# A change to a kernel

A Trainium2 kernel in raw Bass. Each change is traced through the code before it is run; then its result is given, and at the end why.

## The inputs

From the reference program:

~~~python
kernel_name = 'mk_pixart_resid_d1_seqx_r2_b1ee68'
~~~

The reference program's inputs, by name, type and shape:

~~~text
x: float32 [4, 1024, 512]
ctx_1024: float32 [4, 64, 512]
condB_tau: float32 [4]
fside_BxS2_0: float32 [4, 64]
L0_xcond_Wq: float32 [512, 512]
L0_xcond_bq: float32 [512]
L0_xcond_Wk: float32 [512, 512]
L0_xcond_bk: float32 [512]
L0_xcond_Wv: float32 [512, 512]
L0_xcond_bv: float32 [512]
L0_xcond_Wo: float32 [512, 512]
L0_xcond_bo: float32 [512]
L0_ffn_gate_w: float32 [8, 512]
L0_ffn_up_w: float32 [8, 512, 512]
L0_ffn_up_b: float32 [8, 512]
L0_ffn_down_w: float32 [8, 512, 512]
L0_ffn_down_b: float32 [8, 512]
L0_ffn_sh_up_w: float32 [512, 512]
L0_ffn_sh_up_b: float32 [512]
L0_ffn_sh_down_w: float32 [512, 512]
L0_ffn_sh_down_b: float32 [512]
~~~

## The kernel

This version passes the check below. Parts that the changes do not touch are left out, as marked.

~~~python
from contextlib import ExitStack
import numpy as np
import concourse.bass as bass
from concourse import mybir
F32 = mybir.dt.float32
F16 = mybir.dt.float16
BF16 = mybir.dt.bfloat16
I32 = mybir.dt.int32
ALU = mybir.AluOpType
ACT = mybir.ActivationFunctionType
AX = mybir.AxisListType
P = 128
B, S, D, H, SK = 4, 1024, 512, 16, 64
DK = D // H
KB = D // P
TOKENS = B * S
TILES = TOKENS // P
TB = S // P
PAIRS = H // 2
QUADS = H // 4
VW = 2 * DK + 2
E = 8
PLACES = E + 1
TOPK = 2
SB = 2 * P
SLOTS = (TOKENS * TOPK + E * (SB - 1)) // SB
PADS = (SLOTS * SB - TOKENS * TOPK) // P
WSCALE = 16.0
EPS = 1e-5
EARLY = 4
META = 24
ROW = D + META
XROW = 2 * D
HI, LO = 0, 1
PRODUCTS = ((HI, HI), (HI, LO), (LO, HI))
def build_program(nc, x, ctxT, tau, delta, wqT, wkT, wvT, woT, bq, bk, bv, bo,
                  gateT, ffn_w, up_b, down_b, out):
    ctx = ExitStack()
    with ctx:
        def sb(name, shape, dt=F32):
            return ctx.enter_context(nc.sbuf_tensor(name, shape, dt))
        def sem(name):
            return ctx.enter_context(nc.semaphore(name))
        xrows = nc.dram_tensor("xrows", [TILES, P, XROW], F32).ap()
        sorted_rows = nc.dram_tensor("sorted_rows", [SLOTS * SB, ROW], F32).ap()
# ... lines 46 to 52 left out
        def cut(tensor, key, words, dt=F32):
# ... lines 54 to 62 left out
        zero_row = keep(ROW)
        logits = keep(TILES * E).rearrange("p (t e) -> p t e", e=E)
        slot_place = keep(SLOTS, I32)
        pad_pos = keep(PADS, I32)
# ... lines 67 to 81 left out
        rden = keep(H)
        ones3 = keep(P // 2, BF16)[0:3, :]
        cuts["att"] = ATT0
        def att(words, dt=F32):
            return cut(arena, "att", words, dt)
        wq = att(KB * D, F16).rearrange("p (h k n) -> p h k n", h=2, k=KB)
        wo = att(KB * D, F16).rearrange("p (h k n) -> p h k n", h=2, k=KB)
        kblk = att(B * QUADS * 4 * SK).rearrange("p (b g n) -> p b g n", b=B, g=QUADS)
        vblk = att(B * PAIRS * VW, F16).rearrange("p (h b r n) -> p h b r n", h=2, b=B, r=PAIRS)
        delta3 = att(B * SK // 2, BF16)[0:3, :].rearrange("p (b n) -> p b n", b=B)
        bo_b = att(D)
        shb_b = att(D)
        xT = att(2 * KB * S // 2, F16).rearrange("p (h k t) -> p h k t", h=2, k=KB)
        qT = att(2 * KB * 4 * P).rearrange("p (i k t) -> p i k t", i=2, k=KB)
        xin = att(2 * D).rearrange("p (i n) -> p i n", i=2)
        xn1 = att(2 * D).rearrange("p (i n) -> p i n", i=2)
        xhl = att(2 * D, F16).rearrange("p (i h n) -> p i h n", i=2, h=2)
        x_first = arena[:, cuts["att"]:cuts["att"] + TB * D].rearrange("p (t n) -> p t n", t=TB)
        prob = att(2 * H * SK).rearrange("p (i n) -> p i n", i=2)
        phl = att(2 * H * SK, F16).rearrange("p (i h n) -> p i h n", i=2, h=2)
        assert TB * D <= 4 * H * SK
        pT = att(H * SK, F16).rearrange("p (h r t) -> p h r t", h=2, r=PAIRS)
        xres = att(2 * D).rearrange("p (i n) -> p i n", i=2)
        att_o = att(D)
        ohl = att(D, F16).rearrange("p (h n) -> p h n", h=2)
        oT = att(D, F16).rearrange("p (h k t) -> p h k t", h=2, k=KB)
        xrow = att(2 * XROW).rearrange("p (i n) -> p i n", i=2)
        xn2 = att(D)
        nT = att(D, F16).rearrange("p (h k t) -> p h k t", h=2, k=KB)
        wstage = att(2 * D).rearrange("p (i n) -> p i n", i=2)
        assert cuts["att"] <= ARENA, cuts["att"]
# ... lines 113 to 123 left out
        v_f = pro(B * D).rearrange("p (b r n) -> p b r n", b=B, r=PAIRS)
# ... lines 125 to 134 left out
        assert cuts["pro"] <= ATT0
# ... lines 136 to 141 left out
        cuts["routed"] = cuts["ffn"]
        def routed(words, dt=F32):
            return cut(arena, "routed", words, dt)
        slot_meta = routed(NMETA * 2 * META).rearrange("p (i u n) -> p i u n", i=NMETA, u=2)
        wbias = routed(2 * D).rearrange("p (u n) -> p u n", u=2)
# ... lines 147 to 153 stand in the diff
        estage = ffn(2 * D).rearrange("p (i n) -> p i n", i=2)
        sc_rows = ffn(NROW * RBUF).rearrange("p (i n) -> p i n", i=NROW)
        eT = ffn(2 * D, F16).rearrange("p (i h k t) -> p i h k t", i=2, h=2, k=KB)
# ... lines 157 to 164 left out
        assert cuts["ffn"] <= ARENA, cuts["ffn"]
        def parts(row):
            return row[:, 0:D].bitcast(F16).rearrange("p (h n) -> p h n", h=2)
        psum = ctx.enter_context(nc.psum_tensor("psum", [P, 8, 512], F32))
        scores_ps = psum[:, 0:2, :].rearrange("p a n -> p (a n)")
        probT_ps = psum[:, 2:4, :].rearrange("p a n -> p (a n)").bitcast(F16).rearrange(
            "p (h r t) -> p h r t", h=2, r=PAIRS)
        att_ps = psum[:, 4:6, :].rearrange("p a n -> p (a n)").rearrange("p (r n) -> p r n", r=PAIRS)
        gate_ps = psum[:, 4, VW:VW + E]
        turn_ps = psum[:, 6, :]
        turn16_ps = turn_ps.bitcast(F16).rearrange("p (h k t) -> p h k t", h=2, k=KB)
        proj_ps = psum[:, 7, :]
        first_q_ps = (proj_ps, psum[:, 5, :])
        eturn16_ps = [psum[:, 0 + i, :].bitcast(F16).rearrange("p (h k t) -> p h k t", h=2, k=KB) for i in range(2)]
# ... lines 179 to 181 left out
        sdown_ps = [psum[:, 6 + u, :] for u in range(2)]
        def s2(name):
            return [sem(f"{name}0"), sem(f"{name}1")]
        ident_cleared, id_ready, consts_ready = sem("ident_cleared"), sem("id_ready"), sem("consts_ready")
        tau_loaded = sem("tau_loaded")
        v_loaded, wo_split = sem("v_loaded"), sem("wo_split")
        kv_loaded, q_loaded, small_loaded, o_loaded = (
            sem("kv_loaded"), sem("q_loaded"), sem("small_loaded"), sem("o_loaded"))
        ctx2_ready, k_mm, k_read, kblk_ready, v_mm, v_read = (
            sem("ctx2_ready"), sem("k_mm"), sem("k_read"), sem("kblk_ready"), sem("v_mm"), sem("v_read"))
        vblk_ready, pro_dve, w_scaled, w_hi_ready, w_split, tau_ready, delta_ready, cleared = (
            sem("vblk_ready"), sem("pro_dve"), sem("w_scaled"), sem("w_hi_ready"), sem("w_split"),
            sem("tau_ready"), sem("delta_ready"), sem("cleared"))
        first_loaded = s2("first_loaded")
        first_stats, first_mv, first_log, first_guess, first_steps, first_rstd = (
            sem("first_stats"), sem("first_mv"), sem("first_log"), sem("first_guess"), sem("first_steps"),
            sem("first_rstd"))
        trash_zeroed = sem("trash_zeroed")
        xin_loaded = s2("xin_loaded")
        ln1_stats, ln1_mv, ln1_rstd, ln1_done = sem("ln1_stats"), sem("ln1_mv"), sem("ln1_rstd"), sem("ln1_done")
        ln1_guess, ln1_steps, ln2_guess, ln2_steps, ln1_log, ln2_log = (
            sem("ln1_guess"), sem("ln1_steps"), sem("ln2_guess"), sem("ln2_steps"), sem("ln1_log"), sem("ln2_log"))
        xhi_done, xlo_done, xturn_done, xT_ready = sem("xhi_done"), sem("xlo_done"), sem("xturn_done"), sem("xT_ready")
        q_mm, q_ready = sem("q_mm"), sem("q_ready")
        scores_done, max_done, sub_done, exp_done, plo_done = (
            sem("scores_done"), sem("max_done"), sem("sub_done"), sem("exp_done"), sem("plo_done"))
        pturn_done, pT_ready, att_done, rden_done, norm_done = (
            sem("pturn_done"), sem("pT_ready"), sem("att_done"), sem("rden_done"), sem("norm_done"))
        ohi_done, olo_done, oturn_done, oT_ready, proj_done = (
            sem("ohi_done"), sem("olo_done"), sem("oturn_done"), sem("oT_ready"), sem("proj_done"))
        xres_loaded = s2("xres_loaded")
        xres_biased, x1_done, ln2_stats, ln2_mv, ln2_rstd, ln2_done = (
            sem("xres_biased"), sem("x1_done"), sem("ln2_stats"), sem("ln2_mv"), sem("ln2_rstd"), sem("ln2_done"))
        nhi_done, nlo_done, nturn_done, nT_ready, gate_done, logits_ready = (
            sem("nhi_done"), sem("nlo_done"), sem("nturn_done"), sem("nT_ready"), sem("gate_done"), sem("logits_ready"))
        xrow_stored, xrow_ready = s2("xrow_stored"), sem("xrow_ready")
        wstage_loaded = s2("wstage_loaded")
        wst_hi, wst_split = sem("wst_hi"), sem("wst_split")
        passed = sem("passed")
        def settled(eng):
            eng.sem_inc(passed, 1)
        def tiled(b, c):
            return b * TB + c
# ... lines 225 to 236 left out
        def transposes(eng, dst, src_hi_lo, n):
            for h in range(2):
                for k in range(n):
                    last = eng.transpose(dst[:, h, k, :], src_hi_lo[:, h, k * P:(k + 1) * P], ident)
            return last
        def split_products(eng, dst, lhs, rhs):
            n = 0
            for k in range(KB):
                for a, c in PRODUCTS:
                    last = eng.matmul(dst, lhs(a, k), rhs(c, k), start=(n == 0), stop=(n == 3 * KB - 1))
# ... lines 247 to 250 left out
        with nc.Block() as block:
            @block.sync
            def _(sp):
# ... lines 254 to 289 left out
                            sp.wait_ge(xrow_ready, tiled(b, t))
                            sp.dma_start(xrows[bass.ds(tiled(b, t - 1), 1)].rearrange("o p n -> p (o n)"),
                                         xrow[:, (t - 1) % 2, :]).then_inc(xrow_stored[(t - 1) % 2], 16)
                batches(sp, batch)
                sp.wait_ge(xrow_stored[0], 16 * TILES // 2)
                sp.wait_ge(xrow_stored[1], 16 * TILES // 2)
                sp.wait_ge(trash_zeroed, 16)
            @block.scalar
            def _(act):
                def guess(i, count, mv, root, mv_done, log_done, done):
                    act.wait_ge(mv_done, count)
                    y = root[:, i, 0:1]
                    act.activation(y, mv, ACT.Ln, bias=eps_c).then_inc(log_done, 1)
                    act.wait_ge(log_done, count)
                    act.activation(y, y, ACT.Exp, scale=-0.5).then_inc(done, 1)
# ... lines 305 to 313 left out
                act.dma_start(upb, up_b).then_inc(small_loaded, 16)
                act.dma_start(gate_f, gateT.rearrange("(k p) e -> p k e", p=P)).then_inc(small_loaded, 16)
                act.dma_start(bv_b, bcast_rows(bv, P)).then_inc(small_loaded, 16)
                act.dma_start(bo_b, bcast_rows(bo, P)).then_inc(small_loaded, 16)
                act.dma_start(shb_b, bcast_rows(down_b[0], P)).then_inc(small_loaded, 16)
                act.wait_ge(consts_ready, 5)
                act.dma_start(out[TOKENS:TOKENS + P, :], zero_row[:, 0:D]).then_inc(trash_zeroed, 16)
                act.wait_ge(first_mv, FIRST)
                act.wait_ge(consts_ready, 5)
                act.activation(root0[:, 0, :], mv0[:, :, 1], ACT.Ln, bias=eps_c).then_inc(first_log, 1)
                act.wait_ge(first_log, 1)
                act.activation(root0[:, 0, :], root0[:, 0, :], ACT.Exp, scale=-0.5).then_inc(first_guess, 1)
                def x_hi(m, count):
# ... lines 327 to 330 left out
                    act.activation(xhl[:, m % 2, HI, :], src, ACT.Copy).then_inc(xhi_done, 1)
# ... lines 332 to 343 left out
                def exps(i, count, pt_count=None):
# ... lines 345 to 347 left out
                    act.activation(phl[:, i, HI, :], prob[:, i, :], ACT.Exp)
# ... lines 349 to 356 left out
                for m in range(TB):
                    if m == KB:
                        act.wait_ge(small_loaded, 80)
                        act.activation(gate[:, HI], gate_f, ACT.Copy, scale=WSCALE).then_inc(w_hi_ready, 1)
                        act.wait_ge(q_loaded, 16)
                        act.activation(wq[:, HI], wq_f, ACT.Copy, scale=WSCALE).then_inc(w_hi_ready, 1)
# ... lines 363 to 371 left out
                act.activation(wo[:, HI], wo_f, ACT.Copy, scale=WSCALE)
# ... lines 373 to 376 left out
                def batch(b, first, last):
                    for t in range(TB + 2 * last):
# ... lines 379 to 391 left out
                        if there(first, last, t):
# ... lines 393 to 395 left out
                            w = weights[:, bass.ds(b, 1), t // KB, HI, t % KB, :].rearrange("p o n -> p (o n)")
# ... lines 397 to 419 left out
            def _(pool):
                pool.memset(ident, 0.0).then_inc(ident_cleared, 1)
                pool.wait_ge(ident_cleared, 1)
                pool.affine_select(out=ident, in_=ident, compare_op=ALU.not_equal, fill=1.0, base=0,
                                   pattern=[[-1, P]], channel_multiplier=1).then_inc(id_ready, 1)
                pool.iota(zero_row[:, D:D + 1].bitcast(I32), pattern=[[0, 1]], base=TOKENS,
                          channel_multiplier=1).then_inc(consts_ready, 1)
                def x_lo(m, count):
                    pool.wait_ge(xhi_done, count(1))
                    src = x_first[:, m, :] if m < TB else xn1[:, m % 2, :]
                    pool.tensor_tensor(xhl[:, m % 2, LO, :], src, xhl[:, m % 2, HI, :],
                                       ALU.subtract).then_inc(xlo_done, 1)
                def p_lo(i, count):
                    pool.wait_ge(exp_done, count)
                    pool.tensor_tensor(phl[:, i, LO, :], prob[:, i, :], phl[:, i, HI, :],
                                       ALU.subtract).then_inc(plo_done, 1)
# ... lines 436 to 442 left out
                pool.tensor_tensor(wo[:, LO], wo_f, wo[:, HI], ALU.subtract).then_inc(wo_split, 1)
                def batch(b, first, last):
                    for t in range(TB + last):
                        if there(first, last, t):
                            pool.wait_ge(xres_loaded[t % 2], b * 64 + 16 * (t // 2 + 1))
                            pool.tensor_tensor(xres[:, t % 2, :], xres[:, t % 2, :], bo_b, ALU.add
# ... lines 449 to 451 left out
                        if there(first, last, t - 1):
                            pool.wait_ge(nhi_done, tiled(b, t))
                            hl = xrow[:, (t - 1) % 2, D:].bitcast(F16)
                            pool.tensor_tensor(hl[:, D:], xn2, hl[:, 0:D], ALU.subtract).then_inc(nlo_done, 1)
                            x1 = xrow[:, (t - 1) % 2, 0:D]
                            pool.tensor_tensor(x1, x1, shb_b, ALU.add).then_inc(xrow_ready, 1)
# ... lines 458 to 461 left out
            def _(dve):
                dve.memset(zero_row[:, 0:D], 0.0).then_inc(consts_ready, 1)
                dve.memset(zero_row[:, D + 1:], 0.0).then_inc(consts_ready, 1)
                dve.memset(ones3, 1.0).then_inc(consts_ready, 1)
                dve.memset(eps_c, EPS).then_inc(consts_ready, 1)
# ... lines 467 to 470 left out
                    settled(dve)
                    dve.bn_aggr(mv1[:, m % 2, :], stat1[:, m % 2, :]).then_inc(ln1_mv, 1)
                def newton(dst, count, var, root, i, guess_done, steps_done, done):
                    y, u = root[:, i, 0:1], root[:, i, 1:2]
                    dve.wait_ge(guess_done, count)
                    dve.scalar_tensor_tensor(out=u, in0=var, scalar=EPS, in1=y, op0=ALU.add, op1=ALU.mult
                                             ).then_inc(steps_done, 1)
                    dve.wait_ge(steps_done, count * 2 - 1)
                    dve.tensor_scalar(u, u, y, -0.5, ALU.mult, ALU.mult).then_inc(steps_done, 1)
                    dve.wait_ge(steps_done, count * 2)
                    dve.scalar_tensor_tensor(out=dst, in0=u, scalar=1.5, in1=y, op0=ALU.add, op1=ALU.mult
                                             ).then_inc(done, 1)
                def norm1(m, count, tile):
                    i = m % 2
                    newton(rstd1[:, i:i + 1], count, mv1[:, i, 1:2], root1, i, ln1_guess, ln1_steps, ln1_rstd)
                    dve.wait_ge(ln1_rstd, count)
                    dve.wait_ge(xlo_done, tile - 1)
                    dve.tensor_scalar(xn1[:, i, :], xin[:, i, :], mv1[:, i, 0:1],
                                      rstd1[:, i:i + 1], ALU.subtract, ALU.mult).then_inc(ln1_done, 1)
                def max_sub(i, count, lo_count=None):
# ... lines 491 to 496 left out
                    dve.tensor_tensor(prob[:, i, :].rearrange("p (h k) -> p h k", h=H), s3,
                                      rowmax[:, i, :].unsqueeze(2).to_broadcast([P, H, SK]),
                                      ALU.subtract).then_inc(sub_done, 1)
# ... lines 500 to 512 left out
                dve.scalar_tensor_tensor(out=term, in0=mv0[:, :, 1], scalar=EPS, in1=guess, op0=ALU.add, op1=ALU.mult
                                         ).then_inc(first_steps, 1)
                dve.wait_ge(first_steps, 1)
                dve.tensor_tensor(term, term, guess, ALU.mult).then_inc(first_steps, 1)
                dve.wait_ge(first_steps, 2)
                dve.tensor_scalar(term, term, -0.5, 1.5, ALU.mult, ALU.add).then_inc(first_steps, 1)
                dve.wait_ge(first_steps, 3)
                dve.tensor_tensor(root, term, guess, ALU.mult).then_inc(first_rstd, 1)
                dve.wait_ge(first_rstd, 1)
                for m in range(FIRST):
                    dst = x_first[:, m, :] if m < TB else xn1[:, 0, :]
                    dve.tensor_scalar(dst, first_tile(m), mv0[:, m, 0:1], root[:, m:m + 1], ALU.subtract, ALU.mult
# ... lines 525 to 531 left out
                step(dve.memset(vblk[:, :, :, :, 2 * DK:], 0.0))
                step(dve.memset(vblk[0:SK, HI, :, :, 2 * DK], WSCALE))
                step(dve.memset(vblk[SK:P, HI, :, :, 2 * DK + 1], WSCALE))
                dve.wait_ge(tau_loaded, 64)
                dve.tensor_scalar(tau_k, tau_b, float(DK) ** -0.5, None, ALU.mult).then_inc(tau_ready, 1)
                dve.wait_ge(id_ready, 1)
                step(dve.tensor_scalar(delta_f[0:3], delta_f[0:3], float(DK) ** -0.5, None, ALU.mult))
                for i in range(3):
                    step(dve.tensor_copy(delta_p[0:3], delta_f[0:3]))
                    step(dve.tensor_tensor(delta_f[0:3], delta_f[0:3], delta_p[0:3], ALU.subtract))
                    if i == 0:
                        step(dve.tensor_scalar(delta_s[0:3], delta_p[0:3], ident[0:3, 0:1], None, ALU.mult))
                    else:
                        step(dve.scalar_tensor_tensor(out=delta_s[0:3], in0=delta_p[0:3],
                                                      scalar=ident[0:3, i:i + 1], in1=delta_s[0:3],
                                                      op0=ALU.mult, op1=ALU.add))
# ... lines 548 to 551 left out
                def w_lo(dst, src, hi, n):
                    dve.wait_ge(w_hi_ready, n)
                    dve.scalar_tensor_tensor(out=dst, in0=src, scalar=WSCALE, in1=hi, op0=ALU.mult, op1=ALU.subtract
# ... lines 555 to 557 left out
                for g in range(QUADS):
                    dve.wait_ge(k_read, g + 1)
                    for j in range(4):
                        r = slice(j * DK, (j + 1) * DK)
                        ins = dve.tensor_tensor(kblk[r, :, g, j * SK:(j + 1) * SK], k_f[r, g],
                                                tau_k[r, :].unsqueeze(2).to_broadcast([DK, B, SK]), ALU.mult)
                    ins.then_inc(kblk_ready, 1)
                for b in range(B):
                    if b == 0:
                        dve.wait_ge(small_loaded, 80)
                    if b == 2:
                        w_lo(gate[:, LO], gate_f, gate[:, HI], 1)
                        w_lo(wq[:, LO], wq_f, wq[:, HI], 2)
                    dve.wait_ge(v_mm, b + 1)
                    for j in range(2):
                        r, c = slice(j * SK, (j + 1) * SK), slice(j * DK, (j + 1) * DK)
                        ins = dve.tensor_tensor(
                            v_f[r, b, :, c], psum[r, 2 + b % 2, :].rearrange("p (r n) -> p r n", r=PAIRS)[:, :, c],
                            bv_b[r].rearrange("p (r n) -> p r n", r=PAIRS)[:, :, c], ALU.add)
# ... lines 577 to 579 left out
                    hi, lo = vblk[:, HI, b, :, 0:2 * DK], vblk[:, LO, b, :, 0:2 * DK]
                    step(dve.tensor_scalar(hi, v_f[:, b], WSCALE, None, ALU.mult))
                    ins = dve.scalar_tensor_tensor(out=lo, in0=v_f[:, b], scalar=WSCALE, in1=hi,
                                                   op0=ALU.mult, op1=ALU.subtract)
# ... lines 584 to 586 left out
                def batch(b, first, last):
                    for t in range(TB + last):
                        if there(first, last, t + 1):
                            max_sub((t + 1) % 2, tiled(b, t + 2), tiled(b, t))
                        if there(first, last, t - 1):
# ... lines 592 to 596 left out
                            dve.scalar_tensor_tensor(out=x1, in0=proj_ps, scalar=1.0 / WSCALE, in1=xres[:, i, :],
                                                     op0=ALU.mult, op1=ALU.add).then_inc(x1_done, 1)
# ... lines 599 to 602 left out
                            dve.bn_aggr(mv2, stat2).then_inc(ln2_mv, 1)
                        if there(first, last, t):
                            dve.wait_ge(att_done, tiled(b, t + 1))
                            dve.reciprocal(rden.rearrange("p (r j) -> p r j", r=PAIRS),
                                           att_ps[:, :, 2 * DK:VW]).then_inc(rden_done, 1)
                            dve.wait_ge(rden_done, tiled(b, t + 1))
                            dve.tensor_tensor(att_o.rearrange("p (r j n) -> p r j n", r=PAIRS, j=2),
                                              att_ps[:, :, 0:2 * DK].rearrange("p r (j n) -> p r j n", j=2),
                                              rden.rearrange("p (r j) -> p r j", r=PAIRS).unsqueeze(3)
                                              .to_broadcast([P, PAIRS, 2, DK]), ALU.mult).then_inc(norm_done, 1)
                            dve.wait_ge(norm_done, tiled(b, t + 1))
                            dve.wait_ge(oturn_done, tiled(b, t))
                            dve.tensor_copy(ohl[:, HI, :], att_o).then_inc(ohi_done, 1)
                            dve.wait_ge(ohi_done, tiled(b, t + 1))
                            dve.tensor_tensor(ohl[:, LO, :], att_o, ohl[:, HI, :], ALU.subtract).then_inc(olo_done, 1)
                        if there(first, last, t - 1):
                            newton(rstd2, tiled(b, t), mv2[:, 1:2], root2, 0, ln2_guess, ln2_steps, ln2_rstd)
                            dve.wait_ge(ln2_rstd, tiled(b, t))
                            if not (first and t == 1):
                                dve.wait_ge(nlo_done, tiled(b, t - 1))
                            dve.tensor_scalar(xn2, x1, mv2[:, 0:1], rstd2, ALU.subtract, ALU.mult).then_inc(ln2_done, 1)
# ... lines 624 to 626 left out
                        if there(first, last, t):
# ... lines 628 to 630 left out
                            dve.scalar_tensor_tensor(out=w[LO], in0=wstage[:, t % 2, :], scalar=WSCALE, in1=w[HI],
                                                     op0=ALU.mult, op1=ALU.subtract).then_inc(wst_split, 1)
# ... lines 633 to 636 left out
            def _(pe):
                def scores(b, col, qi):
                    for a in range(2):
# ... lines 640 to 645 left out
                        last = pe.matmul(bank, ones3, delta3[:, bass.ds(b, 1), :].to_broadcast([3, PAIRS, SK]),
# ... lines 647 to 651 left out
                def project_q(q, dst=proj_ps):
                    half = (q // KB) % 2
                    split_products(pe, dst,
# ... lines 655 to 705 left out
                def batch(b, first, last):
                    for t in range(TB + 2 * last):
                        if there(first, last, t):
                            pe.wait_ge(plo_done, tiled(b, t + 1))
                            pe.wait_ge(pT_ready, tiled(b, t))
                            transposes(pe, probT_ps, phl[:, t % 2], PAIRS).then_inc(pturn_done, 1)
# ... lines 712 to 716 left out
                        if there(first, last, t - 1):
                            if first and t == 1:
                                pe.wait_ge(wo_split, 1)
                            pe.wait_ge(oT_ready, tiled(b, t))
                            pe.wait_ge(q_ready, tiled(b, min(t + KB + 1, TB) if last else t + KB + 1))
                            split_products(pe, proj_ps, lambda part, k: oT[:, part, k, :],
                                           lambda part, k: wo[:, part, k, :]).then_inc(proj_done, 1)
                        if there(first, last, t):
                            pe.wait_ge(pT_ready, tiled(b, t + 1))
                            pe.wait_ge(norm_done, tiled(b, t))
                            if there(first, last, t - 3):
                                pe.wait_ge(logits_ready, tiled(b, t - 2))
                            for r in range(PAIRS):
                                for n, (h, i) in enumerate(PRODUCTS):
                                    mm = pe.matmul(att_ps[:, r, 0:VW], pT[:, h, r, :],
                                                   vblk[:, i, bass.ds(b, 1), r, :].rearrange("p o n -> p (o n)"),
# ... lines 733 to 748 left out
                        if there(first, last, t):
                            pe.wait_ge(olo_done, tiled(b, t + 1))
# ... lines 751 to 754 left out
                            transposes(pe, turn16_ps, ohl, KB).then_inc(oturn_done, 1)
# ... lines 756 to 760 left out
                            next_scores(b, first, last, t + 2)
                batches(pe, batch)
        consts2, iotas_ready, picked, prefix_done, softmax_sub, softmax_exp, routed = (
            sem("consts2"), sem("iotas_ready"), sem("picked"), sem("prefix_done"), sem("softmax_sub"),
            sem("softmax_exp"), sem("routed"))
        pads_placed, pads_scattered = sem("pads_placed"), sem("pads_scattered")
        route_step, downb_loaded = sem("route_step"), sem("downb_loaded")
        U32 = mybir.dt.uint32
        N_IOTA = SLOTS + TILES + E + PADS
        iota_i = rt(1, N_IOTA).rearrange("p a c -> p (a c)").bitcast(I32)
        iota_f = rt(1, N_IOTA).rearrange("p a c -> p (a c)")
        slot_f, thresholds, ranks_f, pad_f = (iota_f[:, 0:SLOTS], iota_f[:, SLOTS:SLOTS + TILES],
                                              iota_f[:, SLOTS + TILES:N_IOTA - PADS], iota_f[:, N_IOTA - PADS:])
        before = rt(1, P, F16).rearrange("p a c -> p (a c)")
# ... lines 775 to 789 left out
        base, pad_start = rt(E, 1), rt(E, 1)
        pad_ge, pad_sum = rt(PADS, E), rt(PADS, 1)
        slot_ge = rt(SLOTS, E)
        slot_sum = rt(SLOTS, 1)
        assert cuts["rt"] <= FFN0
        prefix_ps = psum[:, 6, 0:TILES * E].rearrange("p (t e) -> p t e", e=E)
        totals_ps = psum[:, 7, 0:TILES * E].rearrange("p (t e) -> p t e", e=E)
        def stage_sems(tag):
            names = ("turned", "eT_ready", "up_done", "silu_done", "hhi_done", "hidden_split", "down_done", "y_done")
            return [sem(f"{tag}_{n}") for n in names]
        def up_product(pe, dst, place, j):
            for m in range(KB):
                n = 0
                for k in range(KB):
                    for a, c in PRODUCTS:
                        w = weights[:, place, 0, a, k, m * P:(m + 1) * P] if isinstance(place, int) else \
                            weights[:, bass.ds(place, 1), 0, a, k, m * P:(m + 1) * P].rearrange("p o n -> p (o n)")
                        last = pe.matmul(dst[:, m * P:(m + 1) * P], w, eT[:, j, c, k, :],
# ... lines 808 to 810 left out
        def down_product(pe, dst, place, j):
            n = 0
            for k in range(KB):
                for a, c in PRODUCTS:
                    w = weights[:, place, 1, c, k, :] if isinstance(place, int) else \
                        weights[:, bass.ds(place, 1), 1, c, k, :].rearrange("p o n -> p (o n)")
                    last = pe.matmul(dst, hhl[:, j, a, k * P:(k + 1) * P], w, start=(n == 0), stop=(n == 3 * KB - 1))
# ... lines 818 to 824 left out
        def split_hidden(dve, j, silu_done, hhi_done, hidden_split, count):
            dve.wait_ge(silu_done, count)
            dve.tensor_copy(hhl[:, j, HI, :], hid).then_inc(hhi_done, 1)
            dve.wait_ge(hhi_done, count)
            dve.tensor_tensor(hhl[:, j, LO, :], hid, hhl[:, j, HI, :], ALU.subtract).then_inc(hidden_split, 1)
        TI = 6
        row_loaded = [sem(f"row_loaded{i}") for i in range(NROW)]
        x1_loaded = [sem(f"x1_loaded{i}") for i in range(NROW)]
        sc_loaded = [sem(f"sc_loaded{i}") for i in range(NROW)]
        scattered = [sem(f"scattered{i}") for i in range(NROW)]
        turned, eT_ready, up_done, silu_done, hhi_done, hidden_split, down_done, y_done = stage_sems("shared")
        meta_copied = sem("meta_copied")
        y_stored = s2("y_stored")
        estage_loaded = s2("estage_loaded")
        est_hi, est_split = sem("est_hi"), sem("est_split")
        POOL_CHUNKS = 6
        est_scaled, est_split_first = sem("est_scaled"), sem("est_split_first")
        CHUNKS = [[0, 1], [2], [3], [4, 5], [6], [7], [], []]
        NBODY2 = PLACES - EARLY
        with nc.Block() as block:
# ... lines 845 to 890 left out
            def _(act):
# ... lines 892 to 906 left out
                def body(b, first, last):
                    for t in range(TI + 2 * last):
# ... lines 909 to 912 left out
                        for j in CHUNKS[t]:
                            act.wait_ge(estage_loaded[j % 2], b * 64 + 16 * (j // 2 + 1))
                            w = weights[:, bass.ds(b + EARLY, 1), j // KB, HI, j % KB, :].rearrange("p o n -> p (o n)")
# ... lines 916 to 923 left out
            def _(pool):
                pool.iota(iota_i[:, 0:SLOTS], pattern=[[1, SLOTS]], base=0, channel_multiplier=0)
                pool.iota(iota_i[:, SLOTS:SLOTS + TILES], pattern=[[SB, TILES]], base=0, channel_multiplier=0)
                pool.iota(iota_i[:, SLOTS + TILES:N_IOTA - PADS], pattern=[[-1, E]], base=E, channel_multiplier=0)
                pool.iota(iota_i[:, N_IOTA - PADS:], pattern=[[P, PADS]], base=0, channel_multiplier=1
                          ).then_inc(iotas_ready, 1)
                pool.iota(meta[:, :, 0].bitcast(I32), pattern=[[P, TILES]], base=0, channel_multiplier=1
# ... lines 931 to 938 left out
                pool.affine_select(out=before, in_=before, compare_op=ALU.is_gt, fill=0.0, base=0,
                                   pattern=[[1, P]], channel_multiplier=-1).then_inc(consts2, 1)
# ... lines 941 to 944 left out
                for j in range(POOL_CHUNKS):
                    pool.wait_ge(est_scaled, j + 1)
                    pool.tensor_tensor(weights[:, EARLY, j // KB, LO, j % KB, :], estage[:, j % 2, :],
                                       weights[:, EARLY, j // KB, HI, j % KB, :], ALU.subtract
                                       ).then_inc(est_split_first, 1)
                pool.wait_ge(routed, 1)
                def body(b, first, last):
                    tiles = TI + 2 * last
                    for t in range(tiles):
# ... lines 954 to 961 left out
                        pool.tensor_copy(sc_rows[:, i, D:D + META + TOPK].bitcast(I32),
                                         meta[:, bass.ds(b * TI + t, 1), :].rearrange("p o n -> p (o n)").bitcast(I32)
# ... lines 964 to 966 left out
                        for k in range(TOPK):
                            pool.indirect_dma_start(
                                out=sorted_rows[:, :],
                                out_offset=bass.IndirectOffsetOnAxis(
                                    ap=sc_rows[:, i, D + META + k:D + META + k + 1].bitcast(U32), axis=0),
                                in_=sc_rows[:, i, 0:ROW], in_offset=None).then_inc(scattered[i], 16)
                        if last:
                            pool.wait_ge(pads_placed, 1)
                            for pad in range(2 * t, min(2 * t + 2, PADS)):
                                pool.indirect_dma_start(
                                    out=sorted_rows[:, :],
                                    out_offset=bass.IndirectOffsetOnAxis(ap=pad_pos[:, pad:pad + 1].bitcast(U32),
                                                                         axis=0),
                                    in_=zero_row, in_offset=None).then_inc(pads_scattered, 16)
                bodies(pool, NBODY2, body)
                pool.wait_ge(pads_scattered, 16 * PADS)
# ... lines 983 to 985 left out
            def _(dve):
# ... lines 987 to 992 left out
                def over_experts(v):
                    return v.unsqueeze(2).to_broadcast([P, TILES, E])
                ranks = ranks_f.unsqueeze(1).to_broadcast([P, TILES, E])
                def pick(scores, weight, one_hot):
                    step(dve.tensor_reduce(weight, scores, AX.X, ALU.max))
                    step(dve.tensor_tensor(scratch8, scores, over_experts(weight), ALU.is_equal))
                    step(dve.tensor_tensor(scratch8, scratch8, ranks, ALU.mult))
                    step(dve.tensor_reduce(found, scratch8, AX.X, ALU.max))
                    step(dve.tensor_tensor(one_hot, ranks, over_experts(found), ALU.is_equal))
                def pick_first():
                    step(dve.tensor_reduce(top, logits, AX.X, ALU.max))
                    dve.tensor_tensor(shifted, logits, over_experts(top), ALU.subtract).then_inc(softmax_sub, 1)
# ... lines 1005 to 1008 left out
                    step(dve.tensor_reduce(best, shifted, AX.X, ALU.add))
                    step(dve.reciprocal(best, best))
                    step(dve.tensor_tensor(prob8, shifted, over_experts(best), ALU.mult))
                    pick(prob8, w_first, first_hot)
                def pick_second():
                    step(dve.scalar_tensor_tensor(out=masked, in0=first_hot, scalar=-2.0, in1=prob8,
                                                  op0=ALU.mult, op1=ALU.add))
                    pick(masked, w_second, second_hot)
                    dve.tensor_tensor(picks16, first_hot, second_hot, ALU.add).then_inc(picked, 1)
                def weigh():
                    step(dve.tensor_tensor(best, w_first, w_second, ALU.add))
                    step(dve.tensor_scalar(best, best, 1e-20, None, ALU.add))
                    step(dve.reciprocal(best, best))
                    step(dve.tensor_tensor(w_first, w_first, best, ALU.mult))
                    step(dve.tensor_tensor(w_second, w_second, best, ALU.mult))
                    step(dve.tensor_tensor(scratch8, first_hot, over_experts(w_first), ALU.mult))
                    step(dve.tensor_tensor(masked, second_hot, over_experts(w_second), ALU.mult))
                    step(dve.tensor_tensor(meta[:, :, 1:E + 1], scratch8, masked, ALU.add))
                    step(dve.tensor_scalar(meta[:, :, E + 1:2 * E + 1], meta[:, :, 1:E + 1], 1.0 / WSCALE, None,
                                           ALU.mult))
                def sum_tiles():
# ... lines 1030 to 1033 left out
                    for n, shift in enumerate((1, 2, 4, 8, 16)):
                        dst = sums[n % 2]
                        step(dve.tensor_tensor(dst[:, PAD_T:, :], src[:, PAD_T:, :],
                                               src[:, PAD_T - shift:PAD_T + TILES - shift, :], ALU.add))
                        src = dst
                    return src[:, PAD_T:, :]
                def start_experts(up_to):
                    step(dve.tensor_tensor(counts, up_to[:, TILES - 1, :].unsqueeze(2).to_broadcast([P, E, TILES]),
                                           thresholds.unsqueeze(1).to_broadcast([P, E, TILES]), ALU.is_gt))
                    step(dve.tensor_reduce(used, counts, AX.X, ALU.add))
                    step(dve.tensor_copy(count, up_to[:, TILES - 1, :]))
                    src = used_count_pad
                    for n, shift in enumerate((1, 2, 4)):
                        dst = ends[n % 2]
                        step(dve.tensor_tensor(dst[:, :, PAD_E:], src[:, :, PAD_E:],
                                               src[:, :, PAD_E - shift:PAD_E + E - shift], ALU.add))
                        src = dst
                    end = src[:, :, PAD_E:]
                    step(dve.tensor_tensor(starts, end, used_count, ALU.subtract))
                    step(dve.tensor_scalar(base, starts[:, 0, :], float(SB), None, ALU.mult))
                    return end[:, 0, :]
                def place_pairs(up_to):
                    step(dve.tensor_tensor(places_f, up_to, totals, ALU.subtract))
                    step(dve.tensor_tensor(places_f, prefix_ps, places_f, ALU.add))
                    step(dve.tensor_tensor(places_f, places_f, base.unsqueeze(1).to_broadcast([P, TILES, E]), ALU.add))
                    for k, one_hot in enumerate((first_hot, second_hot)):
                        step(dve.tensor_tensor(scratch8, places_f, one_hot, ALU.mult))
                        step(dve.tensor_reduce(pos_f, scratch8, AX.X, ALU.add))
                        ins = dve.tensor_copy(meta[:, :, META + k].bitcast(I32), pos_f)
                        if k == 0:
                            step(ins)
                    ins.then_inc(routed, 1)
                def place_slots(end):
                    step(dve.tensor_tensor(slot_ge, slot_f.unsqueeze(2).to_broadcast([P, SLOTS, E]),
                                           end.unsqueeze(1).to_broadcast([P, SLOTS, E]), ALU.is_ge))
                    step(dve.tensor_reduce(slot_sum, slot_ge, AX.X, ALU.add))
                    step(dve.tensor_scalar(slot_place, slot_sum, 1.0, float(E), ALU.add, ALU.min))
                def place_pads():
                    step(dve.tensor_tensor(pad_start, base, starts[:, 1, :], ALU.subtract))
                    step(dve.tensor_tensor(pad_ge, pad_f.unsqueeze(2).to_broadcast([P, PADS, E]),
# ... lines 1074 to 1076 left out
                    dve.tensor_tensor(pad_pos, pad_sum, pad_f, ALU.add).then_inc(pads_placed, 1)
                pick_first()
                split_hidden(dve, 0, silu_done, hhi_done, hidden_split, 1)
                def body(b, first, last):
                    for t in range(TI + 2 * last):
# ... lines 1082 to 1091 left out
                        for j in CHUNKS[t]:
# ... lines 1093 to 1097 left out
                            dve.scalar_tensor_tensor(out=w[LO], in0=estage[:, j % 2, :], scalar=WSCALE, in1=w[HI],
                                                     op0=ALU.mult, op1=ALU.subtract).then_inc(est_split, 1)
# ... lines 1100 to 1142 left out
        meta_landed = [sem(f"meta_landed{i}") for i in range(NMETA)]
        sup_done, ssilu_done, shi_done, shid_split = (
            sem("sup_done"), sem("ssilu_done"), sem("shi_done"), sem("shid_split"))
        sdown_done, sy_done, bias_weighted, added = (
            sem("sdown_done"), sem("sy_done"), sem("bias_weighted"), sem("added"))
        sorted_16 = sorted_rows.bitcast(F16)
        with nc.Block() as block:
# ... lines 1150 to 1152 left out
            def _(sp):
                for n in range(SLOTS):
# ... lines 1155 to 1158 left out
                    if n >= NMETA:
                        sp.wait_ge(added, 16 * (2 * (n - NMETA) + 2))
# ... lines 1161 to 1187 left out
                        silu(n + 1, place)
            @block.gpsimd
            def _(pool):
# ... lines 1191 to 1203 stand in the diff
                def split(n):
                    for a in range(2):
                        dve.wait_ge(ssilu_done, 2 * n + a + 1)
# ... lines 1207 to 1209 left out
                        hi, lo = (shl[:, n % 2, h, 2 * a:2 * a + 2, :] for h in (HI, LO))
                        dve.tensor_copy(hi, hid_a).then_inc(shi_done, 1)
                        dve.wait_ge(shi_done, 2 * n + a + 1)
                        dve.tensor_tensor(lo, hid_a, hi, ALU.subtract).then_inc(shid_split, 1)
                split(0)
                for n in range(SLOTS):
                    if n + 1 < SLOTS:
                        split(n + 1)
                    place = place_of(dve, n)
# ... lines 1219 to 1227 stand in the diff
            def _(pe):
                def up(n, place):
                    pe.wait_ge(sT_landed[n % 2], 16 * (n // 2 + 1))
# ... lines 1231 to 1241 left out
                def down(n, place):
                    pe.wait_ge(shid_split, 2 * n + 2)
                    for u in range(2):
                        if n >= 1:
                            pe.wait_ge(sy_done, 2 * (n - 1) + u + 1)
                        split_products(pe, sdown_ps[u], lambda part, k: shl[:, n % 2, part, k, u * P:(u + 1) * P],
# ... lines 1248 to 1281 left out
def kernel(**inputs):
    import concourse.bacc as bacc
    from concourse.bass_utils import run_bass_kernel_spmd
    nc = bacc.Bacc("TRN2", target_bir_lowering=False, num_devices=1)
    arrays = {f"in_{k}": v for k, v in layout(inputs).items()}
    args = [nc.dram_tensor(f"in_{k}", arrays[f"in_{k}"].shape, F32, kind="ExternalInput").ap() for k in INPUTS]
    out = nc.dram_tensor("out", (TOKENS + P, D), F32, kind="ExternalOutput").ap()
    build_program(nc, *args, out)
    r = run_bass_kernel_spmd(nc, [arrays], core_ids=[0])
    return r.results[0]["out"][:TOKENS].reshape(B, S, D)
~~~

## The check

Each version is built for the chip and then run in the instruction-level simulator with its race detector on. The run must end, and the outputs must be finite and agree with the reference within bounds. A version can fail by a data race, a semaphore race, a deadlock, NaN or inf, wrong values, a read of memory that it has not written, or a refusal by the build. The simulator fills memory that was never written with NaN and refuses most reads of bytes that still belong to an earlier tile. The race detector takes semaphore waits and drains, with what follows from them, as order. Queue order serves between TensorE's matmuls and transposes, except in the row-tile case below; on another engine it does not order a compute instruction's write after an earlier compute instruction's read, whatever the distance. It also counts as data races, when nothing orders them, two engines on one PSUM bank and 32-partition quadrant, reads included; two matmuls from different row tiles of one tiling mode into one bank and quadrant; and two Pool instructions in which different Q7 cores both read or both write the same 16 partitions, the cores being counted from each operand's start partition. A wait on an engine's compute instruction covers its earlier compute instructions. Most reads of SBUF or PSUM bytes last written under another tensor's name are refused, padding included.

## Change 1, to the kernel above

~~~diff
--- before.py
+++ after.py
@@ -147,7 +147,7 @@
         sT = routed(2 * KB * SB, F16).rearrange("p (i h k t) -> p i h k t", i=2, h=2, k=KB)
         shid = routed(KB * SB).rearrange("p (m t) -> p m t", m=KB)
         shl = routed(2 * KB * SB, F16).rearrange("p (i h k t) -> p i h k t", i=2, h=2, k=KB)
-        sout = routed(2 * D).rearrange("p (i n) -> p i n", i=2)
+        sout = routed(4 * D).rearrange("p (i u n) -> p i u n", i=2, u=2)
         assert cuts["routed"] <= ARENA, cuts["routed"]
         x1_rows = ffn(NROW * D).rearrange("p (i n) -> p i n", i=NROW)
         rows = ffn(NROW * D).rearrange("p (i n) -> p i n", i=NROW)
@@ -1191,13 +1191,13 @@
                 for n in range(SLOTS):
                     for u in range(2):
                         pool.wait_ge(sy_done, 2 * n + u + 1)
-                        if 2 * n + u > 0:
-                            pool.wait_ge(added, 16 * (2 * n + u))
+                        if u == 0 and n >= 1:
+                            pool.wait_ge(added, 32 * n)
                         pool.indirect_dma_start(
                             out=out[:, :],
                             out_offset=bass.IndirectOffsetOnAxis(ap=slot_meta[:, n % NMETA, u, 0:1].bitcast(U32),
                                                                  axis=0),
-                            in_=sout[:, u, :], in_offset=None, compute_op=ALU.add).then_inc(added, 16)
+                            in_=sout[:, n % 2, u, :], in_offset=None, compute_op=ALU.add).then_inc(added, 16)
                 pool.wait_ge(added, 16 * 2 * SLOTS)
             @block.vector
             def _(dve):
@@ -1219,9 +1219,9 @@
                     for u in range(2):
                         dve.wait_ge(sdown_done, 2 * n + u + 1)
                         dve.wait_ge(bias_weighted, 2 * n + u + 1)
-                        if n >= 1:
-                            dve.wait_ge(added, 16 * (2 * (n - 1) + u + 1))
-                        dve.scalar_tensor_tensor(out=sout[:, u, :], in0=sdown_ps[u],
+                        if n >= 2:
+                            dve.wait_ge(added, 32 * (n - 1))
+                        dve.scalar_tensor_tensor(out=sout[:, n % 2, u, :], in0=sdown_ps[u],
                                                  scalar=slot_meta[:, n % NMETA, u, bass.ds(E + place, 1)],
                                                  in1=wbias[:, u, :], op0=ALU.mult, op1=ALU.add).then_inc(sy_done, 1)
             @block.tensor
~~~

### Trace

1. The diff, in order.
 - `sout` grows from `routed(2 * D)`, shape [P, u, D], to `routed(4 * D)`, shape [P, i, u, D]. It is the last cut of the `routed` area.
 - Pool, third block: the wait on `added` before each accumulating scatter into `out` now stands only at `u == 0 and n >= 1`, with the value 32n. The source becomes `sout[:, n % 2, u, :]`.
 - Vector engine, third block: the wait on `added` moves from `n >= 1` with 16(2(n-1)+u+1) to `n >= 2` with 32(n-1). The destination becomes `sout[:, n % 2, u, :]`.

2. Space. `sout` goes from 1024 to 2048 words, which is 4 KiB more per partition. The sizes `NMETA`, `NROW` and `ARENA` are not printed, so no total can be formed. The printed terms of `routed` other than `slot_meta` are now 1024 + 2048 + 1024 + 2048 + 2048 = 8192 words. The neighbouring `ffn` cuts start at the same place, and three of them scale with `NROW`. Nothing printed shows the assert failing.

3. New operands. `sout[:, n % 2, u, :]` is [P, 512] F32 with unit step, partitions 0-127, in SBUF. The Vector engine writes it from `sdown_ps[u]` (the one PSUM tensor input) and `wbias[:, u, :]`. Pool reads it as a DMA source after `sy_done >= 2n+u+1`. Every word read was written under that name just before, so no unwritten byte enters from this side.

4. Does the Vector engine overwrite a half of `sout` still being sent?
 - n=0 and n=1 write copies 0 and 1 for the first time; no wait is needed.
 - n=2 writes copy 0 after `added >= 32`. The two DMAs of slot 0 give exactly 32.
 - n=3 needs slot 1's DMAs and waits for 64.
 - The last slot is n=38, since SLOTS = (8192 + 8·255)//256 = 10232//256 = 39. It waits for 32·37 = 1184, the total of slots 0..36, and copy 0 was last sent for slot 36.
 The values match the copies.

5. Can increments of a later DMA meet these waits early? The Trainium skill (the DMA page) warns that two DMAs in flight on one semaphore can fill each other's count. Here the DMAs of slot n start only after Pool sees `added >= 32n`, so nothing from slot n is counted before slots 0..n-1 are whole. At 32(n-1) only the 2(n-1) DMAs of slots 0..n-2 can have contributed. Within a slot both DMAs are in flight, yet every printed wait asks for a multiple of 32. The sync engine's wait is 16(2(n-NMETA)+2) = 32(n-NMETA+1), again a slot boundary. The final Pool wait is 16·2·39 = 1248, all of them. The semaphore is sound.

6. What did the removed wait order? Before, scatter (n, 1) waited for 16(2n+1), so scatter (n, 0) had landed. Now scatter (n, 1) waits only for `sy_done >= 2n+2`, which the Vector engine raises without any wait on slot n's first scatter. At n=0: Pool sees `sy_done >= 1`, issues (0,0), sees `sy_done >= 2`, issues (0,1), with no `added` in between. At n=1 Pool waits for 32 and then issues (1,0) and (1,1) the same way. So u=0 and u=1 of every slot may be in flight together. Both are `compute_op=ALU.add` into `out[:, :]`. The Trainium skill's DMA page states that an accumulate reads its destination and writes later with nothing holding the bytes, and that the same queue does not order two DMAs. Question: do the two halves ever name the same row?

7. Real tokens. A slot belongs to one expert, and `pick_second` masks the first choice, so a token appears once per expert. The two halves therefore name different token rows. Closed for rows below TOKENS = 4096.

8. Pad rows. Row number: `pool.iota(zero_row[:, D:D + 1].bitcast(I32), pattern=[[0, 1]], base=TOKENS, channel_multiplier=1)`, so partition p carries 4096 + p. Only 128 trash rows exist. PADS = (39·256 - 8192)/128 = 1792/128 = 14, so each trash row is used by 14 pads. The pad positions are `pad_sum + pad_f`, with `pad_f` = 128·pad + p; lines 1074-1076, which finish `pad_sum`, are left out. `pad_start` is `base - starts[:, 1, :]`, which fits a position equal to the pad number plus an offset per expert, so the pads of one expert are consecutive numbers at the end of its last slot.

9. By hand: an expert whose last slot holds 100 real rows has 156 pads at positions 100..255. Half u=0 has 28 of them, numbers q..q+27; half u=1 has q+28..q+155, which is all 128 residues mod 128. The 28 trash rows of u=0 are named again by u=1. Within one half at most 128 consecutive pads stand, so rows are unique in one DMA; the overlap is only between the two halves.

10. Must such a slot occur? The 1792 pads lie in at most 8 expert tails plus wholly unused slots at the end. With no unused slot the average is 224 pads per expert, so some tail has more than 128. With an unused slot, all 256 of its positions are pads and both halves name all 128 trash rows. Either way at least one slot has two unordered read-modify-writes on the same DRAM rows, on any input.

11. Do the values suffer? The pad metadata is zero (`dve.memset(zero_row[:, D + 1:], 0.0)`) and `kernel` returns `[:TOKENS]`, so a lost addition in a trash row does not reach the result. Wrong values are not the way it fails; the unordered accesses themselves are the fault. The two scatters of one tile into `sorted_rows` in the second block also go without a wait between them, but their positions are distinct, so they say nothing about overlapping rows.

12. Weighing. `sout` reuse, semaphore counts and operands close. What remains is the pair of accumulating scatters of one slot meeting on trash rows 4096..4223, with the only ordering wait removed and a collision forced by counting pads. The forecast is a data race on DRAM; the remaining doubt is whether the detector follows the indirect rows.

Verdict before the run: it fails with a data race (chance of passing: 27 in 100).

### Result

The version failed with a data race.

~~~text
RaceCondition: Single-core race (core 0)
READ(out) without proper synchronization with prior op WRITE(out) that updates added to 176, but this READ only waited on added >= 160. Both are SDMA packets (numbered per (queue, engine) ring, over the whole run, in the order their producers registered them): prior is packet #120 on SWDGE queue 0 (qPoolDynamic) engine 0; current is packet #121 on SWDGE queue 0 (qPoolDynamic) engine 0: same ring (engine 0), but no packet from #120 up to (not including) #121 carries DMB, and a bit on the later packet itself orders nothing before it. Remedy: DMB on the earlier packet (or one between them) if the [cut]
Prior Instruction I-12266 :  PL DMACopy out=[dt.float32@out_set:[[512, 4224], [1, 512]]] in=[dt.float32@arena_set+48832:[[51620, 128], [1, 512]], dt.uint32@arena_set+41520:[[51620, 128], [1, 1]], R[Pool_last_index_12264]] queue=qPoolDynamic mode=Copy oob_is_err=True cce_op=AluOpType.add single_packet=False ant_dge_precooked=False  update:S[added]+=16
Current Instruction I-12270 :  PL DMACopy out=[dt.float32@out_set:[[512, 4224], [1, 512]]] in=[dt.float32@arena_set+49344:[[51620, 128], [1, 512]], dt.uint32@arena_set+41544:[[51620, 128], [1, 1]], R[Pool_last_index_12268]] queue=qPoolDynamic mode=Copy oob_is_err=True cce_op=AluOpType.add single_packet=False ant_dge_precooked=False  update:S[added]+=16
~~~

## Trying a fix

Step 6 found this fault. The prior packet belongs to scatter (5, 0), whose increment makes 16·11 = 176; the current packet belongs to (5, 1), covered only to 32·5 = 160. Pool's `if u == 0 and n >= 1:` removed the wait; restoring it keeps the double `sout`.

~~~diff
--- before.py
+++ after.py
@@ -1192,6 +1192,6 @@
                     for u in range(2):
                         pool.wait_ge(sy_done, 2 * n + u + 1)
-                        if u == 0 and n >= 1:
-                            pool.wait_ge(added, 32 * n)
+                        if 2 * n + u > 0:
+                            pool.wait_ge(added, 16 * (2 * n + u))
                         pool.indirect_dma_start(
                             out=out[:, :],
~~~

Scatter (n, u) now waits for all 2n+u earlier ones, so trash rows are never accumulated by two DMAs at once and increments of `added` form a chain. The Vector engine's wait of 32(n-1) still covers slots 0..n-2, the last use of its copy. No wait cycle arises, since Pool waits only on earlier scatters. The build already accepted the space. The doubt is left-out lines that leaned on the Vector engine's older, stricter wait. Chance of passing: 93 in 100.

The patched version passed the check.

The run confirms that the restored wait closes the race and that no other check fails; it was not run on a chip. Pool also waits on `sy_done`, not only on earlier scatters as said before the run; of the scatters, the Vector engine's printed wait on `added` before that increment asks only for those of slots 0..n-2, so it closes no cycle with them. The patch cures the fault, since each accumulate now starts after the last has landed. It gives up the overlap of a slot's two scatters, also where their rows are distinct, so the change to Pool's wait is taken back; the second copy of `sout` and the Vector engine's later wait stay. Separate trash rows per half would be another place to mend.

## Why change 1 failed

The deciding rule is the Trainium skill's DMA page: the same ring does not make a later DMA's read wait for an earlier DMA's write, and overlapping accumulates can lose additions. Before the change, `pool.wait_ge(added, 16 * (2 * n + u))` kept the scatters apart. On a chip the lost additions are likely zeros, in rows that `[:TOKENS]` discards, so the result is likely unharmed (not run).

The trace in hindsight. Steps 6 to 10 decided it. The counts hold on recounting: 39 slots, 14 pad tiles, 1184 and 1248 for the last waits, 8192 words. Step 8 inferred the consecutive pad numbering with lines of `pad_sum` left out. The count in step 10 needs only more than 128 pads on 128 rows to force a shared row; that the two pads lie in different halves rests on that numbering. Step 2 could not form a space total, and both runs got past the build, which settles it. The doubt in step 12 about indirect rows likely closes too: slots 0 to 4 had the same unordered pair, and slot 5 is the one reported. The patched version keeps the reuse of `sout` that step 4 found sound.

To carry over. When a wait between two accumulating indirect DMAs is removed, count whether their index lists can share any row, padding and trash rows included, since the same queue and ring does not order them.
